# Rebalance the later two SAGE passes: fewer binned blocks, six plain groups per block, with matching event positions and count assert

A Trainium2 kernel in raw Bass, reviewed for correctness before it was run.

## The reference

~~~python
import numpy as np
import jax
import jax.numpy as jnp
def _softmax(x, axis=-1):
    return jax.nn.softmax(x, axis=axis)
def _gelu(x):
    return jax.nn.gelu(x, approximate=True)
def _silu(x):
    return jax.nn.silu(x)
def _sigmoid(x):
    return jax.nn.sigmoid(x)
def _layernorm(x, axis=-1, eps=1e-05):
    m = jnp.mean(x, axis=axis, keepdims=True)
    v = jnp.var(x, axis=axis, keepdims=True)
    return (x - m) / jnp.sqrt(v + eps)
def _scatter_add(tgt, idx, src, axis=0):
    return tgt.at[idx].add(src)
def _segment_sum(src, seg, n):
    return jax.ops.segment_sum(src, seg, n)
kernel_name = 'mk_gnn_resnorm_d4_gnn_r8_66adf8'
def setup_inputs(seed: int=0):
    np.random.seed(seed)
    _w = jnp.asarray
    def _rec_inputs():
        import jax
        import jax.numpy as jnp
        _gk = jax.random.key(seed)
        x = -0.0005121 + 1.001 * jax.random.normal(jax.random.fold_in(_gk, 1), (6250, 64), jnp.float32)
        _s = jax.random.randint(jax.random.fold_in(_gk, 2), (100000,), 0, 6250, jnp.int32)
        _d = jax.random.randint(jax.random.fold_in(_gk, 3), (100000,), 0, 6250, jnp.int32)
        _loop = jnp.arange(6250, dtype=jnp.int32)
        src = jnp.concatenate([_s, _d, _loop])
        dst = jnp.concatenate([_d, _s, _loop])
        _o = jnp.argsort(dst, stable=True)
        src = src[_o]
        dst = dst[_o]
        edge_attr_16 = 0.000196303 + 1.00016 * jax.random.normal(jax.random.fold_in(_gk, 11), (206250, 16), jnp.float32)
        edge_attr_64 = 4.59472e-05 + 1.00006 * jax.random.normal(jax.random.fold_in(_gk, 12), (206250, 64), jnp.float32)
        edge_weight = jax.random.uniform(jax.random.fold_in(_gk, 14), (206250,), jnp.float32, 0.0, 0.999998)
        return (x, src, dst, edge_attr_16, edge_attr_64, edge_weight)
    x, src, dst, edge_attr_16, edge_attr_64, edge_weight = _rec_inputs()
    def _L0_gnn_setup():
        import jax, jax.numpy as jnp
        import numpy as np
        N, E, D, EA = (6250, 200000, 64, 16)
        def _glorot(key, shape):
            fan_in, fan_out = (shape[0], shape[1])
            lim = (6.0 / (fan_in + fan_out)) ** 0.5
            return jax.random.uniform(key, shape, jnp.float32, -lim, lim)
        def _sage_conv(x, src, dst, ea, Wl, bl, Wr):
            msg = jax.nn.relu(x[src] + ea)
            s = jax.ops.segment_sum(msg, dst, num_segments=N)
            cnt = jax.ops.segment_sum(jnp.ones((msg.shape[0],), msg.dtype), dst, num_segments=N)
            agg = s / jnp.maximum(cnt, 1.0)[:, None]
            return agg @ Wl + bl + x @ Wr
        key = jax.random.key(seed)
        ks = jax.random.split(key, 16)
        inp = {'x': jax.random.normal(ks[0], (N, D), jnp.float32), 'edge_index': jax.random.randint(ks[1], (2, E), 0, N, jnp.int32), 'edge_attr': jax.random.normal(ks[2], (E, EA), jnp.float32), 'emb_ea': jax.random.normal(ks[3], (EA, D), jnp.float32)}
        for i in range(3):
            inp[f'Wl{i}'] = _glorot(ks[4 + 3 * i], (D, D))
            inp[f'bl{i}'] = jnp.zeros((D,), jnp.float32)
            inp[f'Wr{i}'] = _glorot(ks[5 + 3 * i], (D, D))
        return inp
    _L0_gnn_all = _L0_gnn_setup()
    _L0_gnn_in = {k: v for k, v in _L0_gnn_all.items() if k in ('emb_ea', 'Wl0', 'bl0', 'Wr0', 'Wl1', 'bl1', 'Wr1', 'Wl2', 'bl2', 'Wr2')}
    del _L0_gnn_all
    def _L1_gnn_setup():
        import jax, jax.numpy as jnp
        import numpy as np
        N_NODES = 6250
        N_EDGES = 100000
        D = 64
        def _wgin_layer(x, src, dst, edge_weight, W1, W2):
            msg = edge_weight[:, None] * x[src]
            agg = jax.ops.segment_sum(msg, dst, num_segments=x.shape[0])
            h = jax.nn.relu(agg @ W1.T)
            return h @ W2.T
        key = jax.random.key(seed)
        ks = jax.random.split(key, 7)
        x = jax.random.normal(ks[0], (N_NODES, D), dtype=jnp.float32)
        edge_index = jax.random.randint(ks[1], (2, N_EDGES), 0, N_NODES, dtype=jnp.int64)
        edge_weight = jax.random.uniform(ks[2], (N_EDGES,), dtype=jnp.float32)
        scale = 1.0 / np.sqrt(D)
        W1_0 = jax.random.normal(ks[3], (D, D), dtype=jnp.float32) * scale
        W2_0 = jax.random.normal(ks[4], (D, D), dtype=jnp.float32) * scale
        W1_1 = jax.random.normal(ks[5], (D, D), dtype=jnp.float32) * scale
        W2_1 = jax.random.normal(ks[6], (D, D), dtype=jnp.float32) * scale
        return {'x': x, 'edge_index': edge_index, 'edge_weight': edge_weight, 'W1_0': W1_0, 'W2_0': W2_0, 'W1_1': W1_1, 'W2_1': W2_1}
    _L1_gnn_all = _L1_gnn_setup()
    _L1_gnn_in = {k: v for k, v in _L1_gnn_all.items() if k in ('W1_0', 'W2_0', 'W1_1', 'W2_1')}
    del _L1_gnn_all
    def _L2_gnn_setup():
        import jax, jax.numpy as jnp
        import numpy as np
        N_NODES = 12500
        key = jax.random.key(seed)
        k1, k2, k3 = jax.random.split(key, 3)
        E, D = (156250, 64)
        edge_index = jax.random.randint(k1, (2, E), 0, N_NODES, dtype=jnp.int64)
        x = jax.random.normal(k2, (N_NODES, D), dtype=jnp.float32)
        W = jax.random.normal(k3, (E, D), dtype=jnp.float32)
        return {'edge_index': edge_index, 'x': x, 'W': W}
    _L2_gnn_all = _L2_gnn_setup()
    _L2_gnn_in = {k: v for k, v in _L2_gnn_all.items() if k in ()}
    del _L2_gnn_all
    def _L3_gnn_setup():
        import jax, jax.numpy as jnp
        import numpy as np
        H, C = (8, 8)
        NEG_SLOPE = 0.2
        def _leaky_relu(x):
            return jnp.where(x > 0, x, NEG_SLOPE * x)
        def _gat_layer(x, src, dst, W, a_src, a_dst, b):
            N = x.shape[0]
            h = (x @ W.T).reshape(N, H, C)
            alpha_s = jnp.einsum('nhc,hc->nh', h, a_src)
            alpha_d = jnp.einsum('nhc,hc->nh', h, a_dst)
            e = _leaky_relu(alpha_s[src] + alpha_d[dst])
            e_max = jax.ops.segment_max(e, dst, num_segments=N)
            e_exp = jnp.exp(e - e_max[dst])
            denom = jax.ops.segment_sum(e_exp, dst, num_segments=N)
            alpha = e_exp / denom[dst]
            msg = alpha[:, :, None] * h[src]
            out = jax.ops.segment_sum(msg, dst, num_segments=N)
            return out.reshape(N, H * C) + b
        key = jax.random.key(seed)
        ks = jax.random.split(key, 14)
        N, E = (12500, 200000)
        inp = {'x': jax.random.normal(ks[0], (N, 64), dtype=jnp.float32), 'edge_index': jax.random.randint(ks[1], (2, E), 0, N, dtype=jnp.int64)}
        s = 0.1
        for i, tag in enumerate(['1', '2', '3']):
            k0, k1, k2 = (ks[2 + 4 * i], ks[3 + 4 * i], ks[4 + 4 * i])
            inp['W' + tag] = jax.random.normal(k0, (H * C, 64), dtype=jnp.float32) * s
            inp['as' + tag] = jax.random.normal(k1, (H, C), dtype=jnp.float32) * s
            inp['ad' + tag] = jax.random.normal(k2, (H, C), dtype=jnp.float32) * s
            inp['b' + tag] = jnp.zeros((H * C,), dtype=jnp.float32)
        return inp
    _L3_gnn_all = _L3_gnn_setup()
    _L3_gnn_in = {k: v for k, v in _L3_gnn_all.items() if k in ('W1', 'as1', 'ad1', 'b1', 'W2', 'as2', 'ad2', 'b2', 'W3', 'as3', 'ad3', 'b3')}
    del _L3_gnn_all
    return {'x': x, 'src': src, 'dst': dst, 'edge_attr_16': edge_attr_16, 'edge_attr_64': edge_attr_64, 'edge_weight': edge_weight, 'L0_gnn_emb_ea': _L0_gnn_in['emb_ea'], 'L0_gnn_Wl0': _L0_gnn_in['Wl0'], 'L0_gnn_bl0': _L0_gnn_in['bl0'], 'L0_gnn_Wr0': _L0_gnn_in['Wr0'], 'L0_gnn_Wl1': _L0_gnn_in['Wl1'], 'L0_gnn_bl1': _L0_gnn_in['bl1'], 'L0_gnn_Wr1': _L0_gnn_in['Wr1'], 'L0_gnn_Wl2': _L0_gnn_in['Wl2'], 'L0_gnn_bl2': _L0_gnn_in['bl2'], 'L0_gnn_Wr2': _L0_gnn_in['Wr2'], 'L1_gnn_W1_0': _L1_gnn_in['W1_0'], 'L1_gnn_W2_0': _L1_gnn_in['W2_0'], 'L1_gnn_W1_1': _L1_gnn_in['W1_1'], 'L1_gnn_W2_1': _L1_gnn_in['W2_1'], 'L3_gnn_W1': _L3_gnn_in['W1'], 'L3_gnn_as1': _L3_gnn_in['as1'], 'L3_gnn_ad1': _L3_gnn_in['ad1'], 'L3_gnn_b1': _L3_gnn_in['b1'], 'L3_gnn_W2': _L3_gnn_in['W2'], 'L3_gnn_as2': _L3_gnn_in['as2'], 'L3_gnn_ad2': _L3_gnn_in['ad2'], 'L3_gnn_b2': _L3_gnn_in['b2'], 'L3_gnn_W3': _L3_gnn_in['W3'], 'L3_gnn_as3': _L3_gnn_in['as3'], 'L3_gnn_ad3': _L3_gnn_in['ad3'], 'L3_gnn_b3': _L3_gnn_in['b3']}
def reference(x, src, dst, edge_attr_16, edge_attr_64, edge_weight, L0_gnn_emb_ea, L0_gnn_Wl0, L0_gnn_bl0, L0_gnn_Wr0, L0_gnn_Wl1, L0_gnn_bl1, L0_gnn_Wr1, L0_gnn_Wl2, L0_gnn_bl2, L0_gnn_Wr2, L1_gnn_W1_0, L1_gnn_W2_0, L1_gnn_W1_1, L1_gnn_W2_1, L3_gnn_W1, L3_gnn_as1, L3_gnn_ad1, L3_gnn_b1, L3_gnn_W2, L3_gnn_as2, L3_gnn_ad2, L3_gnn_b2, L3_gnn_W3, L3_gnn_as3, L3_gnn_ad3, L3_gnn_b3):
    import jax
    import jax.numpy as jnp
    def _L0_gnn_ref(x, edge_index, edge_attr, emb_ea, Wl0, bl0, Wr0, Wl1, bl1, Wr1, Wl2, bl2, Wr2):
        import jax, jax.numpy as jnp
        import numpy as np
        N, E, D, EA = (6250, 200000, 64, 16)
        def _glorot(key, shape):
            fan_in, fan_out = (shape[0], shape[1])
            lim = (6.0 / (fan_in + fan_out)) ** 0.5
            return jax.random.uniform(key, shape, jnp.float32, -lim, lim)
        def _sage_conv(x, src, dst, ea, Wl, bl, Wr):
            msg = jax.nn.relu(x[src] + ea)
            s = jax.ops.segment_sum(msg, dst, num_segments=N)
            cnt = jax.ops.segment_sum(jnp.ones((msg.shape[0],), msg.dtype), dst, num_segments=N)
            agg = s / jnp.maximum(cnt, 1.0)[:, None]
            return agg @ Wl + bl + x @ Wr
        src, dst = (edge_index[0], edge_index[1])
        ea = edge_attr @ emb_ea
        x = jax.nn.relu(_sage_conv(x, src, dst, ea, Wl0, bl0, Wr0))
        x = jax.nn.relu(_sage_conv(x, src, dst, ea, Wl1, bl1, Wr1))
        x = _sage_conv(x, src, dst, ea, Wl2, bl2, Wr2)
        return x
    def _L1_gnn_ref(x, edge_index, edge_weight, W1_0, W2_0, W1_1, W2_1):
        import jax, jax.numpy as jnp
        import numpy as np
        N_NODES = 6250
        N_EDGES = 100000
        D = 64
        def _wgin_layer(x, src, dst, edge_weight, W1, W2):
            msg = edge_weight[:, None] * x[src]
            agg = jax.ops.segment_sum(msg, dst, num_segments=x.shape[0])
            h = jax.nn.relu(agg @ W1.T)
            return h @ W2.T
        src = edge_index[0]
        dst = edge_index[1]
        x = _wgin_layer(x, src, dst, edge_weight, W1_0, W2_0)
        x = _wgin_layer(x, src, dst, edge_weight, W1_1, W2_1)
        norm = jnp.linalg.norm(x, axis=1, keepdims=True)
        return x / jnp.maximum(norm, 1e-12)
    def _L2_gnn_ref(edge_index, x, W):
        import jax, jax.numpy as jnp
        import numpy as np
        N_NODES = 12500
        target = edge_index[1]
        messages = x[target] * W
        aggr = jax.ops.segment_sum(messages, target, num_segments=x.shape[0])
        return aggr
    def _L3_gnn_ref(x, edge_index, W1, as1, ad1, b1, W2, as2, ad2, b2, W3, as3, ad3, b3):
        import jax, jax.numpy as jnp
        import numpy as np
        H, C = (8, 8)
        NEG_SLOPE = 0.2
        def _leaky_relu(x):
            return jnp.where(x > 0, x, NEG_SLOPE * x)
        def _gat_layer(x, src, dst, W, a_src, a_dst, b):
            N = x.shape[0]
            h = (x @ W.T).reshape(N, H, C)
            alpha_s = jnp.einsum('nhc,hc->nh', h, a_src)
            alpha_d = jnp.einsum('nhc,hc->nh', h, a_dst)
            e = _leaky_relu(alpha_s[src] + alpha_d[dst])
            e_max = jax.ops.segment_max(e, dst, num_segments=N)
            e_exp = jnp.exp(e - e_max[dst])
            denom = jax.ops.segment_sum(e_exp, dst, num_segments=N)
            alpha = e_exp / denom[dst]
            msg = alpha[:, :, None] * h[src]
            out = jax.ops.segment_sum(msg, dst, num_segments=N)
            return out.reshape(N, H * C) + b
        N = x.shape[0]
        loops = jnp.arange(N, dtype=edge_index.dtype)
        src = jnp.concatenate([edge_index[0], loops])
        dst = jnp.concatenate([edge_index[1], loops])
        x = jax.nn.relu(_gat_layer(x, src, dst, W1, as1, ad1, b1))
        x = jax.nn.relu(_gat_layer(x, src, dst, W3, as3, ad3, b3))
        return _gat_layer(x, src, dst, W2, as2, ad2, b2)
    edge_index = jnp.stack([src, dst])
    x = _layernorm(x + _L0_gnn_ref(x, edge_index, edge_attr_16, L0_gnn_emb_ea, L0_gnn_Wl0, L0_gnn_bl0, L0_gnn_Wr0, L0_gnn_Wl1, L0_gnn_bl1, L0_gnn_Wr1, L0_gnn_Wl2, L0_gnn_bl2, L0_gnn_Wr2), axis=-1)
    x = _layernorm(x + _L1_gnn_ref(x, edge_index, edge_weight, L1_gnn_W1_0, L1_gnn_W2_0, L1_gnn_W1_1, L1_gnn_W2_1), axis=-1)
    x = _layernorm(x + _L2_gnn_ref(edge_index, x, edge_attr_64), axis=-1)
    x = _layernorm(x + _L3_gnn_ref(x, edge_index, L3_gnn_W1, L3_gnn_as1, L3_gnn_ad1, L3_gnn_b1, L3_gnn_W2, L3_gnn_as2, L3_gnn_ad2, L3_gnn_b2, L3_gnn_W3, L3_gnn_as3, L3_gnn_ad3, L3_gnn_b3), axis=-1)
    return x
_drawn_inputs = setup_inputs
def setup_inputs(seed=0):
    import zlib
    import numpy as np
    out = dict(_drawn_inputs(seed))
    spreads = {'L0_gnn_bl0': (0.0, 0.443),
     'L0_gnn_bl1': (0.0, 0.323),
     'L0_gnn_bl2': (0.0, 0.281),
     'L3_gnn_b1': (0.0, 0.307),
     'L3_gnn_b2': (0.0, 0.1),
     'L3_gnn_b3': (0.0, 0.1)}
    factors = {'edge_weight': 200.0,
     'L3_gnn_as1': 5.349,
     'L3_gnn_ad1': 200.0,
     'L3_gnn_as2': 200.0,
     'L3_gnn_ad2': 200.0,
     'L3_gnn_as3': 64.0,
     'L3_gnn_ad3': 200.0}
    for name, (base, spread) in spreads.items():
        noise = np.random.default_rng([zlib.crc32(name.encode()), seed]).standard_normal(out[name].shape)
        drawn = base * np.exp(spread * noise) if base else spread * noise
        out[name] = jnp.asarray(drawn.astype(out[name].dtype))
    for name, factor in factors.items():
        out[name] = (out[name] * factor).astype(out[name].dtype)
    return out
~~~

## The kernel before

This version passed the check below.

Parts that the change does not touch are left out, as marked.

~~~python
import itertools
import numpy as np
import concourse.bass as bass
from concourse import mybir
from concourse.alu_op_type import AluOpType as ALU
from contextlib import ExitStack
F32 = mybir.dt.float32
B16 = mybir.dt.bfloat16
I32 = mybir.dt.int32
ACT = mybir.ActivationFunctionType
AX = mybir.AxisListType.X
N, E, D, EA, H, C = 6250, 206250, 64, 16, 8, 8
P = 128
G = 7
GE = G * P
NG = -(-E // GE)
EP = NG * GE
CH = 512
NCH = -(-(N + 64) // CH)
NP = NCH * CH
TC = CH // P
WIN = 32
SUB = P // H
NSUB = WIN // SUB
R = 3
RR = 6
ROW = D + H
BIG = float(2 ** 50)
EPS = 1e-5
SLOPE = 0.2
PARTS = 3
PART = NG // PARTS
TS = NP // P
GB = 4
SL = 112
MW = 120
NBK = 46
PC = 4
NPC = TS // PC
PW = D + 4
UB = 6
LEAD = 2
GR = 12
QUAD = P // WIN
QUADS = [QUAD, G - QUAD]
BLOADS = 16 * (1 + len(QUADS))
AHEAD = 3
SAGE_BLOCKS, SAGE_GROUPS = 33, 3
GC = 13
NGC = TS // GC
assert TS == PC * NPC and TS == GC * NGC and NG == PARTS * PART and 2 * NG <= 512
assert N * 2521 < 1 << 24 and all(n * 2521 >> 17 == n // TS for n in range(N))
assert NG - GB * NBK == NBK + 1 and NG == (GB + SAGE_GROUPS) * SAGE_BLOCKS
assert NBK % UB and SAGE_BLOCKS % UB and RR == UB and RR % R == 0 and RR * (NG // RR) < NG
def ds(start, size):
    return bass.ds(start, size)
def bc(ap, shape, axis):
    return ap.unsqueeze(axis).broadcast_to(shape)
class Sem:
    def __init__(self, handle):
        self.handle, self.base = handle, 0
    def at(self, count):
        return self.base + count
    def done(self, total):
        self.base += total
def due(count):
    return not isinstance(count, int) or count > 0
class Chain:
    def __init__(self, engine, sem):
        self.engine, self.sem, self.n, self.offset, self.per = engine, sem, 0, 0, 0
    def __call__(self, ins):
        self.n += 1
        ins.then_inc(self.sem.handle, 1)
        self.engine.wait_ge(self.sem.handle, self.sem.at(self.offset + self.n))
    def mark(self, ins):
        self.n += 1
        ins.then_inc(self.sem.handle, 1)
    def join(self):
        self.engine.wait_ge(self.sem.handle, self.sem.at(self.offset + self.n))
    def close(self):
        n, self.n = self.n, 0
        return n
def build(nc, A, out):
    ctx = ExitStack()
    with ctx:
        def sb(name, shape, dt=F32):
            return ctx.enter_context(nc.sbuf_tensor(name, shape, dt))
        def sem(name):
            return Sem(ctx.enter_context(nc.semaphore(name)))
        def dram(name, shape):
            return nc.dram_tensor(name, shape, F32, kind="Internal").ap()
        node_table = dram("node_table", (NP, D))
        gat_table = dram("gat_table", (NP, ROW))
        bins = dram("bins", ((NBK * SL + GB * GE) * TS, PW))
        adj = dram("adj", (NBK, P, TS * MW))
        accT = sb("accT", [P, NP])
        auxT = sb("auxT", [P, NP])
        xT = sb("xT", [P, NP])
        X = sb("X", [P, NP // P, D])
        drel = sb("drel", [P, NG, G])
        wgt = sb("wgt", [P, NG, G])
        first = sb("first", [P, NG])
        first_i = sb("first_i", [1, NG], I32)
        span_i = sb("span_i", [1, NG], I32)
        widest = sb("widest", [P, 1])
        bad = sb("bad", [P, 2])
        bad16 = sb("bad16", [P, 1], B16)
        off1 = sb("off1", [P, GB * NBK])
        blockbase = sb("blockbase", [P, NBK])
        maxrank = sb("maxrank", [P, GB * G])
        widest_i = sb("widest_i", [1, 1], I32)
        shift = sb("shift", [P, 1])
        base_col = sb("base_col", [P, 1])
        far_rel = sb("far_rel", [P, G])
        ident = sb("ident", [P, P])
        counts = sb("counts", [P, P + 1])
        ident16 = sb("ident16", [P, P], B16)
        earlier16 = sb("earlier16", [P, P], B16)
        ones16 = sb("ones16", [P, P], B16)
        part1 = sb("part1", [P, 1])
        iota = counts[:, 0:WIN]
        part = sb("part", [P, 1])
        part32 = sb("part32", [P, 1])
        quad = sb("quad", [P, QUAD])
        subnode = sb("subnode", [P, NSUB])
        pick = sb("pick", [P, SUB])
        heads = sb("heads", [P, H])
        widen = sb("widen", [H, ROW])
        denom = sb("denom", [ROW, D])
        blk = sb("blk", [D, H])
        emb = sb("emb", [G * EA, G * D])
        counted = sb("counted", [D, D])
        pairs = {"s0": ("Wl0", "Wr0"), "s1": ("Wl1", "Wr1"), "s2": ("Wl2", "Wr2"), "g0": ("W10", "W20"), "g1": ("W11", "W21")}
        pair = {k: sb(f"pair_{k}", [P, D]) for k in pairs}
        wm = {n: sb(f"w_{n}", [D, D]) for n in ["N1", "N3", "N2"]}
        colnames = ["bl0", "bl1", "bl2", "gb1", "gb3", "gb2", "as1", "ad1", "as3", "ad3", "as2", "ad2"]
        cols = sb("cols", [P, len(colnames)])
        col, col_hi = [{n: cols[h * D:(h + 1) * D, i:i + 1] for i, n in enumerate(colnames)} for h in range(2)]
        scoresel = {k: sb(f"scoresel{k}", [D, 40]) for k in "132"}
        attend = {k: sb(f"attend{k}", [D, D + 40]) for k in "132"}
        zeros = sb("zeros", [P, CH])
        idx = [sb(f"idx{i}", [P, G], I32) for i in range(RR)]
        rows = [sb(f"rows{i}", [P, G, ROW]) for i in range(RR)]
        work = sb("work", [P, 3 * R * GE])
        bufA = [work[:, i * GE:(i + 1) * GE] for i in range(R)]
        far = [work[:, (R + i) * GE:(R + i + 1) * GE] for i in range(R)]
        bufB = [work[:, (2 * R + i) * GE:(2 * R + i + 1) * GE] for i in range(R)]
        sel = [sb(f"sel{i}", [P, G, WIN]) for i in range(R)]
        msg = [sb(f"msg{i}", [P, G, ROW]) for i in range(R)]
        rep = sb("rep", [P, G, P])
        Y = sb("Y", [P, TS, D])
        subcol = sb("subcol", [P, NSUB])
        stcol = sb("stcol", [P, 1])
        submax2 = sb("submax2", [P, NSUB, 2])
        submax = sb("submax", [P, NSUB])
        subpick = sb("subpick", [P, NSUB, SUB])
        U = sb("U", [H, 2, WIN])
        V = sb("V", [H, 2, WIN])
        dif = sb("dif", [H, WIN])
        adw = sb("adw", [H, WIN])
        res = sb("res", [H, WIN])
        avm = sb("avm", [WIN, 2 * H])
        z = sb("z", [P, G, H])
        zpos = sb("zpos", [P, G, H])
        scratch = sb("scratch", [P, 4 * CH + 3 * TC * D + TC * ROW])
        abuf = scratch[:, 0:CH]
        hbuf, xbuf, inverse = [scratch[0:D, i * CH:(i + 1) * CH] for i in range(1, 4)]
        tbuf, ybuf, qbuf = [scratch[:, 4 * CH + i * TC * D:4 * CH + (i + 1) * TC * D].rearrange("p (t d) -> p t d", d=D) for i in range(3)]
        gbuf = scratch[:, 4 * CH + 3 * TC * D:].rearrange("p (t d) -> p t d", d=ROW)
        def lay(region, sizes):
            at, rings = 0, []
            for n, size in sizes:
                rings.append([region[:, at + i * size:at + (i + 1) * size] for i in range(n)])
                at += n * size
            assert at <= region.shape[1]
            return rings
        far_hot, cells, pays = lay(xT[:], [(RR, PC * MW), (RR, PC * PW), (RR, PC * PW)])
        near, turned, adj_out, attr64, attr_first, attr_bin = lay(work[:], [
            (R, PC * SL), (R, PC * P), (R, PC * MW), (R, G * D), (R, P), (GB, P)])
        attr_later = lay(work[:], [(R, PC * SL), (RR, P)])[1]
        pay, aux_sel, meta, rem3 = lay(scratch[:], [(GB, G * PW), (2, G * WIN), (2, GB * G * (PW - D)), (3, GB * G)])
        aux_sel = [x.rearrange("p (j w) -> p j w", w=WIN) for x in aux_sel]
        meta = [x.rearrange("p (j w) -> p j w", w=PW - D) for x in meta]
        rem, remb, ranks = rem3
        blocks = lay(work[:], [(NGC, GC * MW)])[0] + lay(xT[:], [(NGC, GC * MW)])[0]
        NBL = len(blocks)
# ... lines 187 to 196 left out
        GT = GB * G
# ... lines 198 to 212 left out
        scores = ctx.enter_context(nc.psum_tensor("scores", [P, 1024], F32))
        scores2 = ctx.enter_context(nc.psum_tensor("scores2", [P, 1024], F32))
        bank = {i: ctx.enter_context(nc.psum_tensor(f"bank{i}", [P, 512], F32)) for i in [4, 5, 6, 7]}
# ... lines 216 to 255 left out
        loads += [(attend[k][:, 0:D], A["G" + k]) for k in "132"]
        assert PARTS <= TC
        group_dst = accT[0:PART, 0:PARTS * GE].bitcast(I32)
        dst_i = auxT[:, 0:NG * G].bitcast(I32)
        with nc.Block() as block:
# ... lines 261 to 268 left out
            def _(ve):
# ... lines 270 to 287 left out
                link.mark(nc.vector.tensor_scalar(part1[:], part[:], 1.0, None, ALU.add))
                link.mark(nc.vector.tensor_scalar(blockbase[:], counts[:, 0:NBK], float(SL * TS), None, ALU.mult))
                for i in range(R):
                    link.mark(nc.vector.memset(msg[i][:], 1.0))
# ... lines 292 to 306 left out
                link(nc.vector.tensor_tensor(drel[:], drel[:], bc(first[:], [P, NG, G], 2), ALU.subtract))
                of_block = first[:, 0:GB * NBK].rearrange("p (b r) -> p b r", r=GB)
                off = off1[:].rearrange("p (b r) -> p b r", r=GB)
                link(nc.vector.tensor_tensor(off, of_block, of_block[:, :, 0:1].broadcast_to([P, NBK, GB]), ALU.subtract))
                link(nc.vector.tensor_scalar(off1[:], off1[:], 1.0, None, ALU.add))
                placed, clamped = [work[:, i * GB * NBK * G:(i + 1) * GB * NBK * G] for i in range(2)]
                link(nc.vector.tensor_tensor(placed.rearrange("p (g j) -> p g j", j=G), drel[:, 0:GB * NBK, :], bc(off1[:], [P, GB * NBK, G], 2), ALU.add))
                link(nc.vector.tensor_scalar(clamped, placed, 1.0, float(MW), ALU.max, ALU.min))
                link(nc.vector.tensor_tensor(clamped, clamped, placed, ALU.not_equal))
# ... lines 316 to 516 left out
                        pe.sem_clear(token_vector_tensor.handle)
                        nc.tensor.matmul(bank[6][0:H, 0:WIN], heads[:], subpick[:].rearrange("p a b -> p (a b)"),
                                              start=True, stop=True).then_inc(token_tensor_vector.handle, 1)
                        pe.wait_ge(token_vector_tensor.handle, 1)
                        pe.sem_clear(token_vector_tensor.handle)
                        nc.tensor.matmul(bank[6][0:WIN, 64:64 + H], adw[:], ident[0:H, 0:H], start=True, stop=True)
                        nc.tensor.matmul(bank[6][0:WIN, 64 + H:64 + 2 * H], V[:, 1, :], ident[0:H, 0:H],
                                              start=True, stop=True).then_inc(token_tensor_scalar.handle, 1)
                        pe.wait_ge(token_scalar_tensor.handle, 1)
                        pe.sem_clear(token_scalar_tensor.handle)
                        nc.tensor.matmul(bank[5][0:ROW, 64:64 + WIN], widen[:], res[:], start=True, stop=True)
                        for j in range(G):
                            last = nc.tensor.matmul(bank[4][:, j * 2 * H:(j + 1) * 2 * H], bufB[0][0:WIN, j * P:(j + 1) * P],
                                                    avm[:], start=True, stop=True)
                        last.then_inc(token_tensor_vector.handle, 1)
                        pe.wait_ge(token_vector_tensor.handle, 1)
                        pe.sem_clear(token_vector_tensor.handle)
                        for j in range(G):
                            last = nc.tensor.matmul(bank[5][0:ROW, 0:WIN], msg[0][:, j, :], sel[0][:, j, :],
                                                    start=j == 0, stop=j == G - 1)
                        last.then_inc(token_tensor_vector.handle, 1)
                    further(pe, group, window)
                @block.scalar
                def _(ac):
                    def group(g):
                        ac.wait_ge(f_rows.handle, (g + 1) * 16 * G)
                        ac.sem_inc(s_passed.handle, 1)
                        nc.scalar.activation(rep[:].rearrange("p j (a h) -> p j a h", h=H),
                                             bc(rows[0][:, :, D:ROW], [P, G, SUB, H], 2), ACT.Copy
                                             ).then_inc(f_rep.handle, 1)
                    def window(g, k, start):
                        ac.wait_ge(token_vector_scalar.handle, 1)
                        ac.sem_clear(token_vector_scalar.handle)
                        for n in range(NSUB):
                            last = nc.scalar.activation(far[n][:], bufA[0][:].bitcast(I32), ACT.Square,
                                                        bias=subcol[:, n:n + 1], scale=BIG)
                        last.then_inc(token_scalar_vector.handle, 1)
                        ac.wait_ge(token_tensor_scalar.handle, 1)
                        ac.sem_clear(token_tensor_scalar.handle)
                        nc.scalar.activation(res[:], dif[:], ACT.Exp)
                        nc.scalar.activation(avm[:], bank[6][0:WIN, 64:64 + 2 * H], ACT.Copy).then_inc(token_scalar_tensor.handle, 1)
                        ac.wait_ge(token_vector_scalar.handle, 1)
                        ac.sem_clear(token_vector_scalar.handle)
                        nc.scalar.activation(msg[0][:, :, D:ROW], z[:], ACT.Exp).then_inc(token_scalar_vector.handle, 1)
                    further(ac, group, window)
                @block.vector
                def _(ve):
                    nc.vector.memset(shift[:], 0.0).then_inc(f_done.handle, 1)
                    def group(g):
                        ve.wait_ge(f_load.handle, (g + 1) * 32)
                        ve.wait_ge(f_scores.handle, g + 1)
                        settle(ve, nc.vector.memset(shift[:], 0.0))
                    def window(g, k, start):
                        settle(ve, next_window(ve, g))
                        settle(ve, nc.vector.tensor_tensor(base_col[:], first[:, ds(g, 1)], shift[:], ALU.add))
                        settle(ve, nc.vector.tensor_tensor(stcol[:], part[:], base_col[:], ALU.add))
                        settle(ve, nc.vector.tensor_scalar(bufB[0][0:WIN, :], bufA[0][0:WIN, :].bitcast(I32), stcol[0:WIN, :],
                                                           None, ALU.is_equal))
                        nc.vector.tensor_scalar(subcol[:], subnode[:], base_col[:], -BIG, ALU.add, ALU.mult).then_inc(token_vector_scalar.handle, 1)
                        ve.wait_ge(token_scalar_vector.handle, 1)
                        ve.sem_clear(token_scalar_vector.handle)
                        for n in range(NSUB):
                            for h in range(2):
                                part_cols = slice(h * 512, min(GE, (h + 1) * 512))
                                last = nc.vector.tensor_tensor_reduce(
                                    out=far[n][:, part_cols], in0=scores[:, part_cols],
                                    in1=far[n][:, part_cols], scale=1.0, scalar=-3.0e38, op0=ALU.subtract,
                                    op1=ALU.max, accum_out=submax2[:, n, h:h + 1])
                        settle(ve, last)
                        settle(ve, nc.vector.tensor_reduce(submax[:], submax2[:], AX, ALU.max))
                        nc.vector.tensor_tensor(subpick[:], bc(submax[:], [P, NSUB, SUB], 2),
                                                     bc(pick[:], [P, NSUB, SUB], 1), ALU.mult).then_inc(token_vector_tensor.handle, 1)
                        ve.wait_ge(token_tensor_vector.handle, 1)
                        ve.sem_clear(token_tensor_vector.handle)
                        start = nc.s_assert_within(start, 0, N, skip_runtime_bounds_check_because="a window starts at or below the last destination")
                        m = xT[0:H, ds(start, WIN)]
                        a = auxT[0:H, ds(start, WIN)]
                        nc.vector.tensor_copy(adw[:], a)
                        settle(ve, nc.vector.tensor_tensor(U[:, 0, :], m, a, ALU.add))
                        settle(ve, nc.vector.tensor_tensor(m, m, bank[6][0:H, 0:WIN], ALU.max))
                        settle(ve, nc.vector.tensor_tensor(U[:, 1, :], m, a, ALU.add))
                        settle(ve, nc.vector.scalar_tensor_tensor(V[:], U[:], SLOPE, U[:], ALU.mult, ALU.max))
                        nc.vector.tensor_tensor(dif[:], V[:, 0, :], V[:, 1, :], ALU.subtract).then_inc(token_vector_tensor.handle, 1)
                        ve.wait_ge(token_tensor_vector.handle, 1)
                        ve.sem_clear(token_tensor_vector.handle)
                        ed = bank[4][:, 0:G * 2 * H].rearrange("p (j v) -> p j v", v=2 * H)
                        settle(ve, nc.vector.tensor_tensor(z[:], rows[0][:, :, D:ROW], ed[:, :, 0:H], ALU.add))
                        settle(ve, nc.vector.scalar_tensor_tensor(z[:], z[:], SLOPE, z[:], ALU.mult, ALU.max))
                        settle(ve, nc.vector.tensor_tensor(z[:], z[:], ed[:, :, H:2 * H], ALU.subtract))
                        nc.vector.tensor_scalar(z[:], z[:], 0.0, None, ALU.min).then_inc(token_vector_scalar.handle, 1)
                        ve.wait_ge(token_scalar_vector.handle, 1)
                        ve.sem_clear(token_scalar_vector.handle)
                        nc.vector.tensor_tensor(msg[0][:, :, 0:D].rearrange("p j (h c) -> p j h c", c=C),
                                                     rows[0][:, :, 0:D].rearrange("p j (h c) -> p j h c", c=C),
                                                     bc(msg[0][:, :, D:ROW], [P, G, H, C], 3), ALU.mult).then_inc(token_vector_tensor.handle, 1)
                        ve.wait_ge(token_tensor_vector.handle, 1)
                        ve.sem_clear(token_tensor_vector.handle)
                        w = accT[0:ROW, ds(start, WIN)]
                        settle(ve, nc.vector.tensor_tensor(w, w, bank[5][0:ROW, 64:64 + WIN], ALU.mult))
                        settle(ve, nc.vector.tensor_tensor(w, w, bank[5][0:ROW, 0:WIN], ALU.add))
                    def closing(g):
                        nc.vector.memset(base_col[:], 0.0).then_inc(f_done.handle, 1)
                    further(ve, group, window, closing)
        def over_blocks(body, B):
            for b in range(UB):
                body(b, b, 0)
            def rest(fori):
                with fori(1, B // UB) as it:
                    for u in range(UB):
                        body(it * UB + u, u, it)
                for b in range(UB * (B // UB), B):
                    body(b, b % UB, b // UB)
            return rest
        def after(b, u, it, n):
            return b + n, (u + n) % UB, it + (u + n) // UB
        def laps(per, u, it, j, ring):
            k = per * u + j
            return k % ring, it * (per * UB // ring) + k // ring
        def wait(engine, *pairs):
            some = [(s, c) for s, c in pairs if due(c)]
            for s, c in some:
                engine.wait_ge(s.handle, s.at(c))
            if some:
                engine.sem_inc(s_passed.handle, 1)
        def sage_pass(name, table, nodes, B, per, first_pass=False):
            g0, n1 = GB * B, NG - GB * B
            width = D + 1 if first_pass else D
            attr_ring = attr_first if first_pass else attr_later
            AR = len(attr_ring)
            ea_banks = [bank[0]]
            at_plain = [5] if first_pass else [1, 5, 9]
            at_sums = 8
            flush = [0, 3, 7, 12] if first_pass else [3, 7, 12]
            add_at = 2 if first_pass else 4
            at_bin = [1, 4, 7, 10]
            at_aux = [2, 4, 6, 9, 11]
            assert len(at_plain) == per and n1 - per * B in (0, 1)
            spare = list(range(per * B, n1))
            pieces = NPC * B
            cellf = [c.rearrange("p (k w) -> p k w", w=PW) for c in cells]
            payf = [c.rearrange("p (k w) -> p k w", w=PW) for c in pays]
            lo16 = [c.bitcast(B16).rearrange("p (k w) -> p k w", w=2 * PW)[0:SL, :, 2 * D + 1:2 * D + 2] for c in pays]
            binf = [c.rearrange("p (j w) -> p j w", w=PW) for c in pay]
            spread, adj_sum = [bank[2], bank[1]], bank[4]
            joint = [bank[3]] if first_pass else [bank[3], bank[4]]
            sums = [bank[5]] if first_pass else [bank[5], bank[7]]
            JR, SR = len(joint), len(sums)
            plain_sum = bank[6][0:width, 0:WIN]
            aux_sum = bank[7][D:P, 0:WIN]
            rank_sum = bank[0][:, G * D:G * D + TS]
            stored = bins[0:NBK * SL * TS, :].rearrange("(b p t) w -> b p (t w)", p=SL, t=TS)
            def acc_of(b, j):
                return (per + 1) * b + j
            def spot(b, u, it, i, n):
                return (*after(b, u, it, (i + n) // NPC), (i + n) % NPC)
            def binned_ahead(b):
                return first_pass and not (isinstance(b, int) and b + LEAD >= B)
            with nc.Block() as block:
                @block.sync
                def _(sp):
                    def plain_loads(b, u, it, j):
                        n = per * b + j
                        s, lap = laps(per, u, it, j, RR)
                        wait(sp, (s_rows[s], 16 * G * lap))
                        sp.dma_start(idx[s][:], A["src"][ds(n + g0, 1), :, :].rearrange("o p j -> (o p) j")
                                     ).then_inc(s_idx[s].handle, 16)
                        a, lap = laps(per, u, it, j, AR)
                        wait(sp, (q["ea_ready"], n - AR + 1))
                        sp.dma_start(attr_ring[a][0:G * EA, :], A["attr16"][ds(n + g0, 1), :, :].rearrange("o k e -> (o k) e")
                                     ).then_inc(s_attr[a].handle, 16)
                    def source_load(b, u):
                        wait(sp, (q["ids_split"], b - 1))
                        sp.dma_start(ids[u % 2][:].rearrange("p (r j) -> p r j", r=GB),
                                     A["src"][ds(GB * b, GB), :, :].rearrange("r p j -> p r j")).then_inc(s_ids[u % 2].handle, 16)
                    def bin_load(b, r):
                        m = GB * b + r
                        wait(sp, (q["bin_ea_ready"], m - GB + 1))
                        sp.dma_start(attr_bin[r][0:G * EA, :], A["attr16"][ds(m, 1), :, :].rearrange("o k e -> (o k) e")
                                     ).then_inc(s_attr_bin[r].handle, 16)
                    def aux_load(b, u, it, j):
                        g = (GB + per) * b + j
                        s, lap = laps(GB + per, u, it, j, R)
                        wait(sp, (q["aux_ready"], g - R + 1))
                        sp.dma_start(attr64[s], A["attr64"][ds(g, 1), :, :].rearrange("o p f -> (o p) f")
                                     ).then_inc(s_attr64[s].handle, 16)
                    def body(b, u, it):
                        ahead = after(b, u, it, LEAD)
                        for i in range(NPC):
                            if first_pass:
                                if binned_ahead(b):
                                    if i == 0:
                                        source_load(*ahead[:2])
                                    if i in at_bin:
                                        bin_load(ahead[0], at_bin.index(i))
                                if i in at_aux:
                                    aux_load(b, u, it, at_aux.index(i))
                            if i in at_plain and not (isinstance(b, int) and b == B - 1):
                                plain_loads(*after(b, u, it, 1), at_plain.index(i))
                    if first_pass:
                        for b in range(LEAD):
                            source_load(b, b)
                            for r in range(GB):
                                bin_load(b, r)
                    for j in range(per):
                        plain_loads(0, 0, 0, j)
                    over_blocks(body, B)(sp.Fori)
                    end = after(B - 1, (B - 1) % UB, (B - 1) // UB, 1)
                    for n in spare:
                        plain_loads(*end, 0)
                    if first_pass:
                        aux_load(*end, 0)
                @block.gpsimd
                def _(po):
                    def scatter(b, u):
                        for r in range(GB):
                            m = GB * b + r
                            wait(po, (q["pay_ready"], m + 1), (q["slot_ready"], b + 1),
                                 *([(s_blank[u % 2], half(u, b))] if r == 0 else []))
                            for j in range(G):
                                nc.gpsimd.indirect_dma_start(bins, bass.IndirectOffsetOnAxis(slots[u % 2][:, r * G + j:r * G + j + 1], 0),
                                                             binf[r][:, j, :], None).then_inc(s_binned[r].handle, 16)
                    def half(u, b):
                        return 16 * (b // 2 + 1) if isinstance(b, int) else 8 * (b - u % 2) + 16
                    def gather(b, u, it, j):
                        n = per * b + j
                        s, lap = laps(per, u, it, j, RR)
                        wait(po, (s_idx[s], 16 * lap + 16), (q["rows_free"], n - RR + 1))
                        for k in range(G):
                            nc.gpsimd.indirect_dma_start(rows[s][:, k, 0:D], None, table,
                                                         bass.IndirectOffsetOnAxis(idx[s][:, k:k + 1], 0)
                                                         ).then_inc(s_rows[s].handle, 16)
                    def body(b, u, it):
                        for j in range(per):
                            gather(b, u, it, j)
                        if binned_ahead(b):
                            scatter(b + LEAD, u + LEAD)
                    if first_pass:
                        for b in range(LEAD):
                            scatter(b, b)
                    over_blocks(body, B)(po.Fori)
                    for n in spare:
                        gather(*after(B - 1, (B - 1) % UB, (B - 1) // UB, 1), 0)
                @block.tensor
                def _(pe):
                    def spread_cells(qn, b, u, it, i):
                        s, lap = laps(NPC, u, it, i, RR)
                        wait(pe, (s_pays[s], 16 * lap + 16), (q["near_ready"], qn - 1))
                        for c in range(PC):
                            last = nc.tensor.matmul(spread[(NPC * u + i) % 2][:, c * SL:(c + 1) * SL], lo16[s][:, c, :].broadcast_to([SL, P]),
                                                    ident16[0:SL, 0:SL], start=True, stop=True)
                        last.then_inc(q["spread"].handle, 1)
                    def fetch(qn, k, i):
                        wait(pe, (q["near_ready"], qn + 1), (q["joined"], qn - JR + 1))
                        for c in range(PC):
                            last = nc.tensor.matmul(joint[k % JR][0:SL, c * D:(c + 1) * D], near[k % R][:, c * SL:(c + 1) * SL],
                                                    nodes[:, i * PC + c, :], start=True, stop=True)
                        last.then_inc(q["fetched"].handle, 1)
                    def adjacency(b, u, i):
                        qn, k = NPC * b + i, NPC * u + i
                        wait(pe, (q["weighed"], qn + 1), (q["far_hot_ready"], qn + 1), (q["adj_out_ready"], qn))
                        for c in range(PC):
# ... lines 778 to 835 left out
                    def body(b, u, it):
                        ahead = after(b, u, it, LEAD)
                        for i in range(NPC):
# ... lines 839 to 842 left out
                            if first_pass:
                                if i in at_bin and binned_ahead(b):
                                    bin_event(ahead[0], ahead[1], at_bin.index(i))
                                if i in at_aux:
                                    aux_event(b, u, it, at_aux.index(i))
                            if i in at_plain:
                                plain_event(b, u, it, at_plain.index(i))
                            if first_pass and i == at_sums:
                                plain_sums(b, u, it, 0)
# ... lines 852 to 880 left out
                def _(ve):
# ... lines 882 to 926 left out
                    LINKS = 6 + 3 + 3
# ... lines 928 to 950 left out
                    def place(b, u):
# ... lines 952 to 957 left out
                        link(nc.vector.tensor_tensor(maxrank[:], maxrank[:], ranks[:, :], ALU.max))
                        assert link.close() == LINKS
                    def aux_event(b, u, it, j):
                        g, k = (GB + per) * b + j, (GB + per) * u + j
# ... lines 962 to 969 left out
                    def body(b, u, it):
                        ahead = after(b, u, it, LEAD)
                        for i in range(NPC):
# ... lines 973 to 986 left out
                            if first_pass and i - 1 in at_aux:
                                aux_accumulate((GB + per) * b + at_aux.index(i - 1))
                            if i in at_plain:
                                plain_event(b, u, it, at_plain.index(i))
                            if first_pass and i == at_sums + 1:
                                plain_accumulate(b, u, it, 0)
# ... lines 993 to 1014 left out
                def _(ac):
# ... lines 1016 to 1054 left out
                    def body(b, u, it):
# ... lines 1056 to 1058 left out
                        for i in range(NPC):
                            qn, k = NPC * b + i, NPC * u + i
                            s, lap = laps(NPC, u, it, i, RR)
                            if first_pass and i in at_bin and binned_ahead(b):
                                pack(ahead[0], ahead[1], at_bin.index(i))
                            if i in at_plain:
                                plain_event(b, u, it, at_plain.index(i))
                            rectify(qn, s)
                            if first_pass:
# ... lines 1068 to 1126 left out
        def gin_pass(name, table, nodes):
            B, g0 = NBK, GB * NBK
            n1 = NG - g0
            sums = [bank[5], bank[6]]
# ... lines 1131 to 1222 left out
        def chunks(fori, body, link=None, peeled=1):
# ... lines 1224 to 1233 left out
            if link is not None:
                assert link.close() == link.per
                link.sem.total = link.per * NCH
        def a_chunk_behind(fori, lead, follow):
# ... lines 1238 to 1244 left out
        LO = slice(0, D)
# ... lines 1246 to 1260 left out
        LN_LINKS = 5
# ... lines 1262 to 1282 left out
        HI = slice(D, P)
# ... lines 1284 to 1546 left out
        def gat_dense(k, nxt):
            bias = col["gb" + k]
            with nc.Block() as block:
                @block.vector
                def _(ve):
# ... lines 1552 to 1571 left out
                    def body(c):
# ... lines 1573 to 1575 left out
                        attend_ve(ve, c - 1) if nxt else finish(c - 1)
                        assert link.close() == (0 if nxt else LN_LINKS)
                    body(1)
                    with ve.Fori(2, NCH) as c:
# ... lines 1580 to 1650 left out
        def gat_pass(name):
# ... lines 1652 to 1670 left out
            with nc.Block() as block:
# ... lines 1672 to 1805 left out
                def _(ve):
# ... lines 1807 to 1896 left out
                    LINKS = 2 + 5 + 1
                    DELAY = 7
                    def body(g, s, it):
# ... lines 1900 to 1908 left out
                        else:
                            assert n == LINKS
                    for i in range(R):
                        link.mark(nc.vector.memset(quads[i][QUADS[1] * WIN:, P:], 0))
# ... lines 1913 to 1939 left out
            gat_further(name)
        sage_pass("sage0", A["x"], X, NBK, 1, True)
        sage_dense(0)
        sage_pass("sage1", node_table, Y, SAGE_BLOCKS, SAGE_GROUPS)
        sage_dense(1)
        sage_pass("sage2", node_table, Y, SAGE_BLOCKS, SAGE_GROUPS)
        sage_dense(2)
        gin_pass("gin0", node_table, X)
# ... lines 1948 to 1956 left out
def constants():
    p = np.arange(P)
    f = np.float32
    c = {"c_ident": np.eye(P, dtype=f), "c_counts": np.tile(np.arange(P + 1, dtype=f), (P, 1)),
# ... lines 1961 to 2006 left out
def kernel(**inputs):
# ... lines 2008 to 2011 left out
    aps = {k: nc.dram_tensor("in_" + k, v.shape, mybir.dt.from_np(v.dtype), kind="ExternalInput").ap()
           for k, v in arrays.items()}
    out = nc.dram_tensor("out", (N, D), F32, kind="ExternalOutput").ap()
# ... lines 2015 to 2018 left out
~~~

## The change

The second and third SAGE passes split the 231 edge groups between binned blocks and plain windowed groups. This version moves that split from 33 blocks with three plain groups each to 23 blocks with six, leaving one spare group for the tail path that the first pass already uses. The six plain events are spread evenly over the 13 pieces of a block, so gathers and plain matmuls fill the gaps in the binned work.

~~~diff
--- before.py
+++ after.py
@@ -44,14 +44,14 @@
 QUAD = P // WIN
 QUADS = [QUAD, G - QUAD]
 BLOADS = 16 * (1 + len(QUADS))
 AHEAD = 3
-SAGE_BLOCKS, SAGE_GROUPS = 33, 3
+SAGE_BLOCKS, SAGE_GROUPS = 23, 6
 GC = 13
 NGC = TS // GC
 assert TS == PC * NPC and TS == GC * NGC and NG == PARTS * PART and 2 * NG <= 512
 assert N * 2521 < 1 << 24 and all(n * 2521 >> 17 == n // TS for n in range(N))
-assert NG - GB * NBK == NBK + 1 and NG == (GB + SAGE_GROUPS) * SAGE_BLOCKS
+assert NG - GB * NBK == NBK + 1 and NG == (GB + SAGE_GROUPS) * SAGE_BLOCKS + 1
 assert NBK % UB and SAGE_BLOCKS % UB and RR == UB and RR % R == 0 and RR * (NG // RR) < NG
 def ds(start, size):
     return bass.ds(start, size)
 def bc(ap, shape, axis):
@@ -643,9 +643,9 @@
             width = D + 1 if first_pass else D
             attr_ring = attr_first if first_pass else attr_later
             AR = len(attr_ring)
             ea_banks = [bank[0]]
-            at_plain = [5] if first_pass else [1, 5, 9]
+            at_plain = [5] if first_pass else [1, 3, 5, 7, 9, 11]
             at_sums = 8
             flush = [0, 3, 7, 12] if first_pass else [3, 7, 12]
             add_at = 2 if first_pass else 4
             at_bin = [1, 4, 7, 10]
~~~

## The check

The check is the build for the chip, then a run in the instruction-level simulator with its race detector on. The run must end, and the outputs must be finite and agree with the reference within bounds. The ways it can end:

A. it passes
B. a data race: two accesses to the same memory (SBUF, PSUM or DRAM) that nothing orders, a PSUM bank conflict among them
C. a semaphore race: a wait that different increments can meet, or an increment or clear that is not ordered with a wait and can change what the wait sees
D. deadlock or hang: instructions wait on each other for ever, whether the build finds the cycle, the simulator stops, or the run times out
E. NaN or inf turns up in an output or on the way
F. wrong values: finite, but they differ from the reference by more than the check allows
G. a read of memory that was never written or still holds another tile's data, or an access out of bounds
H. the build refuses the kernel: no space, an operand or instruction that the hardware rules do not allow, or a check of the builder such as low-precision accumulation
I. the chip stops the program with an error

## The review, before the run

**Group arithmetic: safe.** NG = ceil(206250/896) = 231.
- `g0 = GB * B` is 92 and `n1` is 139 = 6·23 + 1. `spare = [138]`, and `n1 - per * B in (0, 1)` holds.
- 23 % 6 = 5, so the `% UB` assert holds. `len(at_plain) == per` is 6.
- NPC = 52/4 = 13, so positions 1 to 11 all occur. Blocks 0..22 lie inside the 46 that the first pass binned.

**Rings: safe.**
- `laps` with per = 6 and ring 6 adds 6 laps per `it`, and 36 divides evenly.
- The spare call uses `end` = (23, 5, 3). It gives k = 30, slot 0, lap 23, which is group 138 = 6·23.
- `attr_later` has RR = 6 slots. The six prologue loads need `ea_ready` of at most 0, so none waits.
- In block 0 the load of group 6 waits for gather 0 and the first `ea_ready`. The gather of group n waits for `rows_free` n-5. Neither depends on a later event.
- `(NPC*u+i) % 2`, `k % JR` and the other parities survive `it`, since 78 is even.

**Unrolled loop: safe.** Blocks 0..5 are peeled, `Fori(1, 3)` covers 6..17, and 18..22 follow. `binned_ahead` is false in these passes.

**Spare group in a later pass: some doubt.** Until now only the first pass had a spare. The Sync and GpSimd tails shown are generic. The tensor, vector and scalar tails are not shown, and they must drain both group 137 and group 138.

**PSUM.** `plain_sum` is a single region, `bank[6][0:width, 0:WIN]`. Each group's sum must be accumulated before the next group's matmuls. Events are now two pieces apart instead of four. Counted waits would make this slower but not unsafe.

**Order of additions into `accT`: least trusted.** The vector engine adds plain windows and binned block sums to overlapping columns. The Trainium skill (VectorE page) says that the DRAIN after each op does not make a same-engine read-after-write safe, so each addition has to be ordered behind the earlier ones, here by a count of them.
- That count appears to be `acc_of(b, j) = (per + 1) * b + j`. It fits only if the sum of block b-1 is added after its last plain group and before plain group (b, 0).
- In the first pass the block sum is at `add_at` 2 and the plain accumulate at `at_sums + 1` = 9, which fits.
- In later passes `add_at = 4` stays, because `flush` reaches 3 first and probably closes the previous block's sums there. With `[1, 5, 9]` the formula needs plain (b, 0) added at piece 4 or later.
- `at_sums` serves only the first pass. Later passes therefore most likely finish a plain group in the next plain slot, formerly piece 5, after the add at 4.
- With `[1, 3, 5, 7, 9, 11]` the next slot is piece 3, before the add.

Count it for per = 6. After block 0 and piece 1 of block 1, six plain additions are done. Plain (1, 0) at piece 3 would need `acc_of(1, 0)` = 7. The seventh is the sum of block 0, which the same vector engine issues at piece 4. The engine would wait on its own later instruction, and the tensor engine would stall behind it.

A fixed lag of three pieces without wrap fails too, since 11 + 3 = 14 is past piece 12. A wrapping fixed lag, or irregular counts that already put plain 0 before the add, would survive. The hidden bodies decide between these.

**Numerics and windows: safe.** Plain groups start at 92 instead of 132 and need a span of at most 32 nodes. The mean span is about 28, and the first pass's aux events already use WIN-wide windows. Only the addition order changes.

**Build: low risk.** No tensor grows and the changed asserts evaluate true. A hidden per-body link count is the only concern.

Chances: A 35%, B 6%, C 3%, D 45%, E 1%, F 5%, G 2%, H 2%, I 1%.

Forecast: D.

## The result

The version deadlocked.

~~~text
DeadlockException: Deadlock detected!
simulate(): machine quiescent with 5 timeline(s) still parked — deadlock:
  core 0 I-25430: parked on SemWait { wait: SyncWait { sync_type: semaphore, id: 191, ant_name: Some("ea_ready"), wait_mode: sem_ge_imm, wait_value: Some(56), wait_reg: None }, receive_overhead_ns: 0 }
  core 0 I-26799: parked on SemWait { wait: SyncWait { sync_type: semaphore, id: 190, ant_name: Some("rows_free"), wait_mode: sem_ge_imm, wait_value: Some(56), wait_reg: None }, receive_overhead_ns: 8 }
  core 0 I-29557: parked on SemWait { wait: SyncWait { sync_type: semaphore, id: 178, ant_name: Some("near_ready"), wait_mode: sem_ge_imm, wait_value: Some(617), wait_reg: None }, receive_overhead_ns: 12 }
  core 0 I-36200: parked on SemWait { wait: SyncWait { sync_type: semaphore, id: 188, ant_name: Some("accumulated"), wait_mode: sem_ge_imm, wait_value: Some(100), wait_reg: None }, receive_overhead_ns: 11 }
  core 0 I-42476: parked on SemWait { wait: SyncWait { sync_type: semaphore, id: 180, ant_name: Some("joined"), wait_mode: sem_ge_imm, wait_value: Some(615), wait_reg: None }, receive_overhead_ns: 4 }
  Core 0: DVE waits for an instruction of its own.
  The program has branches, so an instruction said to be still to come may never run.
  Core 0: DVE is stuck at I-36200 (EventSemaphore, just before kernel.py:920): accumulated (Sem188) is 99 and must be >= 100. DVE I-36201 (TensorTensor, kernel.py:920) would add 1, but comes 2 instructions after this wait, on the same engine; 299 more instructions would add to it.
  Core 0: PL is stuck at I-26799 (EventSemaphore, just before kernel.py:745): rows_free (Sem190) is 55 and must be >= 56. DVE I-36253 (TensorTensor, kernel.py:911) would add 1, but comes 24 instructions after I-36200, where DVE is stuck; 197 more instructions would add to it.
  Core 0: SP is stuck at I-25430 (EventSemaphore, just before kernel.py:685): ea_ready (Sem191) is 55 and must be >= 56. PE I-29572 (Matmult, kernel.py:797) would add 1, but comes 11 instructions after I-29557, where PE is stuck; 197 more instructions would add to it.
  Core 0: PE is stuck at I-29557 (EventSemaphore, just before kernel.py:765): near_ready (Sem178) is 616 and must be >= 617. DVE I-36234 (TensorScalarPtr, kernel.py:886) would add 1, but comes 14 instructions after I-36200, where DVE is stuck; 423 more instructions would add to it.
  ... the rest is left out
~~~

## The repair

A later version passed the same check. Against the failing version:

~~~diff
--- before.py
+++ after.py
@@ -640,20 +640,20 @@
                 engine.sem_inc(s_passed.handle, 1)
         def sage_pass(name, table, nodes, B, per, first_pass=False):
             g0, n1 = GB * B, NG - GB * B
             width = D + 1 if first_pass else D
             attr_ring = attr_first if first_pass else attr_later
             AR = len(attr_ring)
             ea_banks = [bank[0]]
             at_plain = [5] if first_pass else [1, 3, 5, 7, 9, 11]
             at_sums = 8
-            flush = [0, 3, 7, 12] if first_pass else [3, 7, 12]
-            add_at = 2 if first_pass else 4
+            flush = [0, 3, 7, 12]
+            add_at = 2
             at_bin = [1, 4, 7, 10]
             at_aux = [2, 4, 6, 9, 11]
             assert len(at_plain) == per and n1 - per * B in (0, 1)
             spare = list(range(per * B, n1))
             pieces = NPC * B
             cellf = [c.rearrange("p (k w) -> p k w", w=PW) for c in cells]
             payf = [c.rearrange("p (k w) -> p k w", w=PW) for c in pays]
             lo16 = [c.bitcast(B16).rearrange("p (k w) -> p k w", w=2 * PW)[0:SL, :, 2 * D + 1:2 * D + 2] for c in pays]
             binf = [c.rearrange("p (j w) -> p j w", w=PW) for c in pay]
~~~

## Why

**The fault.** The change sets `at_plain` for later passes to `[1, 3, 5, 7, 9, 11]` but leaves `add_at = 2 if first_pass else 4`. The order promised by `acc_of(b, j)`, `(per + 1) * b + j`, no longer matches the order in which the vector engine issues its additions.

That formula says that before plain group (b, 0) is added to `accT`, all plain groups of block b-1 and that block's binned sum have been added.

**Removing the bases.** `Sem.at` adds the totals of earlier passes. The first pass has 46 blocks, one plain group per block and one spare:
- `near_ready`: 13·46 = 598.
- `ea_ready` and `rows_free`: 47.
- `accumulated`: 2·46 + 1 = 93.

The `done` calls are not printed, but four semaphores agree with these bases, and 617 is above anything the first pass could ask of `near_ready`. The hang is therefore in `sage1`.

- **DVE:** it waits for `accumulated` 100 - 93 = 7 = `acc_of(1, 0)`. It has 99 - 93 = 6, the six plain groups of block 0.
- **`rows_free`:** it is 55 - 47 = 8, so DVE has released groups 0 to 7. It has passed that step of plain event (1, 1), at piece 3 of block 1. Plain (1, 0) is thus being added in the next plain slot.

**Order in code, on DVE.** The waiter, the addition of plain (1, 0), falls at piece 3. The missing seventh increment is the addition of block 0's sum, at piece 4. The holder comes after the waiter on the same engine, so DVE waits for its own later instruction. The tool's "comes 2 instructions after this wait" names I-36201, on the same line. It appears to be the waiting addition's own increment, which is behind the wait too.

**The other engines follow.**
- PL wants `rows_free` 56, so n - 5 = 9 and n = 14. It needs group 8, plain (1, 2), released by DVE.
- SP wants `ea_ready` 56 for the same group 14. The PE instruction that would add it comes after the wait where PE is stuck.
- PE is at line 765, in `spread_cells`. 617 - 598 = 19 = qn - 1, so qn = 20, and it needs a `near_ready` from DVE.
- The `joined` waiter is ACT by elimination. Its detail is left out.

With the old `[1, 5, 9]`, plain (b, 0) was added at piece 5, after the sum at 4.

**The repair.** `add_at = 2` puts the order of additions right. Plain (b-1, 5) is added by piece 1 of block b, the sum of block b-1 is addition 7b at piece 2, and plain (b, 0) follows at piece 3 with its wait for 7b met. The wait stays in force, so nothing is silenced.

`flush = [0, 3, 7, 12]` goes with it. The old pairs were 0 with 2 and 3 with 4, which suggests that a flush must complete the previous block's sums before they are added. The `flush` code is not shown, and `add_at = 2` alone is not run. The first pass already had both values and does not change.

The asserts and the spare group have no part in this message. The 23/6 split enters it through the six positions and the 7 of `acc_of(1, 0)`.

**Not settled.** The vector bodies are left out, so the next-slot addition is inferred from the counts, and the piece of the block sum from the value of `add_at`. What the entry 0 in `flush` does on each engine is not shown either.

## On a chip

Yes, it would hang on a chip as well: the wait stands in the vector engine's own stream ahead of the increment that it needs, and the tool shows no other that could come earlier. The Trainium skill (Debugging Trainium Hangs) names an unsatisfiable set of semaphore waits as a cause of hangs. The rest follows from the code and the counts; not run on a chip.

## The review in hindsight

The review named both the cause and the letter. The deciding step was to read `acc_of` as a required order of additions and set it against the positions of the events: "Plain (1, 0) at piece 3 would need `acc_of(1, 0)` = 7. The seventh is the sum of block 0, which the same vector engine issues at piece 4." The tool's 99 against 100 is that 6 against 7, above the first pass's 93.

It found the unseen lag by asking why the old numbers worked: `add_at = 4` lies between positions 1 and 5 of `[1, 5, 9]`. It also noted that `add_at` stood at 4 because `flush` reached 3 first, and the repair moves those two settings together.

The next-slot lag was marked as likely rather than known, with the alternatives that would have survived. That fits what could be read, and no real flaw shows.

## What to carry to other kernels

When the positions of events in a software schedule change, find every counted wait whose formula fixes an order among events of different kinds, and list the new issue order on the engine that both waits and increments. An increment that comes later on the same engine than the wait that needs it is a deadlock. Position constants that were set as a group, here `at_plain`, `flush` and `add_at`, have to be checked as a group.
